# A change to a kernel

A Trainium2 kernel in Tile for eight cores. Each change is traced through the code before it is run; then its result is given, and at the end why.

## The inputs

From the reference program:

~~~python
kernel_name = 'mk_adj_resnorm_d2_adj_r2_6a0649'
~~~

The reference program's inputs, by name, type and shape, before any split over the cores:

~~~text
x: bfloat16 [2048, 256]
adj: bfloat16 [2048, 2048]
L1_gnn_W_sa: bfloat16 [256, 256]
L1_gnn_a_sa: bfloat16 [1, 512]
L1_gnn_W_gcnb: bfloat16 [256, 256]
L1_gnn_b_gcnb: bfloat16 [256]
L1_gnn_Wa: bfloat16 [1, 512]
L1_gnn_ba: bfloat16 [1]
L1_gnn_Wb: bfloat16 [1, 512]
L1_gnn_bb: bfloat16 [1]
~~~

## The kernel

This version passes the check below.

~~~python
from concourse import bass, mybir
from concourse.libnrt import PhysicalAddress, get_dma_mask_from_physical, logical_to_physical_core_id
F32 = mybir.dt.float32
BF16 = mybir.dt.bfloat16
ALU = mybir.AluOpType
ACT = mybir.ActivationFunctionType
ENG = mybir.EngineType
PSUM = bass.MemoryType.PSUM
GROUPS = [list(range(8))]
BIG = 1e30
D = 256
def input_shard_spec():
    return {"adj": (("core_a", "core_b", "hbm"), None)}
def kernel(tc, ins, outs):
    nc = tc.nc
    x, adj = ins["x"], ins["adj"]
    W_sa, a_sa = ins["L1_gnn_W_sa"], ins["L1_gnn_a_sa"]
    W_g, b_g = ins["L1_gnn_W_gcnb"], ins["L1_gnn_b_gcnb"]
    Wa, ba, Wb, bb = ins["L1_gnn_Wa"], ins["L1_gnn_ba"], ins["L1_gnn_Wb"], ins["L1_gnn_bb"]
    out = outs[0]
    V, S, G, T = nc.vector, nc.scalar, nc.gpsimd, nc.tensor
    AX = mybir.AxisListType.X
    with tc.tile_pool(name="c", bufs=1) as cp, tc.tile_pool(name="w", bufs=2) as wp, tc.tile_pool(
        name="ps", bufs=1, space=PSUM
    ) as pp, tc.manual_schedule(engines={ENG.PE, ENG.DVE, ENG.Activation, ENG.SP, ENG.Pool}):
        a0c = [cp.tile([128, 512], BF16, name=f"a0c{c}") for c in range(4)]
        a1h = [cp.tile([128, 1024], BF16, name=f"a1h{c}") for c in range(2)]
        a_nat = [[a[:] for a in a0c], [a1h[c // 2][:, (c % 2) * 512 : (c % 2 + 1) * 512] for c in range(4)]]
        m_nat = [[cp.tile([128, 512], BF16, name=f"m_nat{t}{c}") for c in range(4)] for t in range(2)]
        x_sb = [cp.tile([128, 4, 257], BF16, name=f"x_sb{c}") for c in range(4)]
        x_loc = cp.tile([128, 2, D], BF16, name="x_loc")
        wsa = cp.tile([128, 2, D], BF16, name="wsa")
        wsaT = cp.tile([128, 2, D], BF16, name="wsaT")
        wg = cp.tile([128, 2, 258], BF16, name="wg")
        wr2 = cp.tile([128, 2, 2], BF16, name="wr2")
        bg_row = cp.tile([1, 258], BF16, name="bg_row")
        a_row = cp.tile([1, 512], BF16, name="a_row")
        a_rep = cp.tile([128, 4, 128], BF16, name="a_rep")
        ones_m = cp.tile([128, 128], BF16, name="ones_m")
        ident = cp.tile([128, 128], BF16, name="ident")
        eps = cp.tile([128, 2], F32, name="eps")
        NH = cp.tile([128, 1], F32, name="NH")
        warm = cp.tile([128, 512], BF16, name="warm")
        dummy = cp.tile([128, 1], F32, name="dummy")
        at = cp.tile([128, 16, 256], BF16, name="at")
        nt = cp.tile([128, 16, 256], BF16, name="nt")
        edge = cp.tile([128, 16, 256], BF16, name="edge")
        eraw = cp.tile([128, 4, 2, 256], BF16, name="eraw")
        sl_sb = cp.tile([128, 256], F32, name="sl_sb")
        et = cp.tile([128, 16, 256], BF16, name="et")
        x1p = [cp.tile([128, 258], BF16, name=f"x1p{t}") for t in range(2)]
        x1a = [cp.tile([128, 8, 130], BF16, name=f"x1a{t}") for t in range(2)]
        x1b = [cp.tile([128, 8, 128], BF16, name=f"x1b{t}") for t in range(2)]
        x1t = cp.tile([128, 2, 256], BF16, name="x1t")
        sr = [cp.tile([128, 8, 1], F32, name=f"sr{t}") for t in range(2)]
        nsr = [cp.tile([128, 8, 1], F32, name=f"nsr{t}") for t in range(2)]
        msr = [cp.tile([128, 8, 1], F32, name=f"msr{t}") for t in range(2)]
        csr = [cp.tile([128, 8, 1], F32, name=f"csr{t}") for t in range(2)]
        th = cp.tile([128, 2, 2], F32, name="th")
        sg = cp.tile([128, 2, 2], F32, name="sg")
        den = cp.tile([128, 2], F32, name="den")
        rden = cp.tile([128, 2], F32, name="rden")
        ca = cp.tile([128, 2], F32, name="ca")
        wl_rep = cp.tile([128, 2, 128], BF16, name="wl_rep")
        pe = cp.tile([128, 2], F32, name="pe")
        uA = cp.tile([128, 2, 256], BF16, name="uA")
        uE = cp.tile([128, 2, 256], BF16, name="uE")
        o_loc = [cp.tile([128, D], BF16, name=f"o_loc{t}") for t in range(2)]
        og = [cp.tile([128, 8, D], BF16, name=f"og{t}") for t in range(2)]
        V.memset(warm[:], 0.0)
        for c in range(4):
            V.memset(x_sb[c][:, :, 256:257], 1.0)
        V.memset(eps[:], 1e-5)
        V.memset(NH[:], -0.5)
        V.memset(og[1][:], 0.0)
        xv = x.rearrange("(c q p) d -> c p q d", p=128, q=4)
        def load_a0(eng, c):
            eng.dma_start(a_nat[0][c], adj[0:128, c * 512 : (c + 1) * 512])
        def load_a1(eng, c):
            eng.dma_start(a1h[c][:], adj[128:256, c * 1024 : (c + 1) * 1024])
        def load_x(eng, c):
            eng.dma_start(x_sb[c][:, :, 0:256], xv[c])
        load_a0(nc.sync, 0)
        load_a0(S, 2)
        load_a0(nc.sync, 1)
        load_a0(S, 3)
        S.activation(dummy[:], eps[:, 0:1], ACT.Sqrt)
        load_a1(nc.sync, 0)
        load_a1(nc.sync, 1)
        load_x(nc.sync, 0)
        load_x(nc.sync, 1)
        nc.sync.dma_start(wsa[:], W_sa.rearrange("(k p) d -> p k d", p=128))
        load_x(nc.sync, 2)
        load_x(nc.sync, 3)
        pid = nc.sync.partition_id()
        nc.sync.dma_start(x_loc[:], x[bass.ds(pid * 256, 256), :].rearrange("(t p) d -> p t d", t=2))
        G.dma_start(a_row[:], a_sa[:, :])
        G.memset(ident[:], 1.0)
        G.affine_select(
            out=ident[:], in_=ident[:], pattern=[[1, 128]], compare_op=ALU.is_equal, fill=0.0, base=0,
            channel_multiplier=-1,
        )
        G.memset(ones_m[:], 1.0)
        G.memset(og[0][:], 0.0)
        coll = tc.collective(
            replica_groups=GROUPS,
            shared_outs=[x1a[0][:], x1b[0][:], x1a[1][:], x1b[1][:], og[0][:], og[1][:]], sems=5,
        )
        cc = coll.__enter__()
        nc.sync.dma_start(wg[:, :, 0:256], W_g.rearrange("(k p) d -> p k d", p=128))
        with nc.allow_non_contiguous_dma(reason="tiny"):
            for n, W in ((0, Wa), (1, Wb)):
                wv = W.rearrange("o (h k p) -> (o p) h k", p=128, k=2)
                nc.sync.dma_start(wg[:, :, 256 + n], wv[:, 0, :])
                nc.sync.dma_start(wr2[:, :, n], wv[:, 1, :])
            nc.sync.dma_start(bg_row[:, 0:256], b_g.rearrange("(o n) -> o n", o=1))
            nc.sync.dma_start(bg_row[:, 256:257], ba.rearrange("(o n) -> o n", o=1))
            nc.sync.dma_start(bg_row[:, 257:258], bb.rearrange("(o n) -> o n", o=1))
        def bank(name, tag="tr", dt=F32):
            return pp.tile([128, 512], dt, name=name, tag=tag, bufs=5 if tag == "tr" else 1)
        def warmup(n, w):
            for _ in range(n):
                T.matmul(w, warm[:, 0:128], warm[:, 0 : w.shape[-1]], start=True, stop=True, skip_group_check=True)
        trs, trs_at = {}, {}
        def a_tr(t, g, tag="tr", eng=S):
            tr = bank(f"tr{t}{g}", tag)
            trs[t, g] = tr
            for q in range(4):
                T.matmul(
                    tr[:, q * 128 : (q + 1) * 128], a_nat[t][g][:, q * 128 : (q + 1) * 128], ident[:],
                    start=(q == 0), stop=(q == 3), skip_group_check=True,
                )
            js, sl = slice(4 * g, 4 * g + 4), slice(t * 128, (t + 1) * 128)
            trs_at[t, g] = lambda e: (e.copy if e is S else e.tensor_copy)(
                at[:, js, sl], tr[:].rearrange("p (q i) -> p q i", q=4)
            )
            if eng is not None:
                trs_at[t, g](eng)
        def m_tr(t, g, eng):
            tr = trs[t, g]
            for q in range(4):
                T.matmul(
                    tr[:, q * 128 : (q + 1) * 128], m_nat[t][g][:, q * 128 : (q + 1) * 128], dg[t][:],
                    start=False, stop=(q == 3), skip_group_check=True,
                )
            js, sl = slice(4 * g, 4 * g + 4), slice(t * 128, (t + 1) * 128)
            src = tr[:].rearrange("p (q i) -> p q i", q=4)
            if eng is S:
                S.copy(nt[:, js, sl], src)
            else:
                V.tensor_copy(nt[:, js, sl], src)
        def mm1(t, g):
            for q in range(4):
                j = 4 * g + q
                T.matmul(
                    acc[t][:, 0:257], nt[:, j, t * 128 : (t + 1) * 128], x_sb[g][:, q, :],
                    start=(j == 0), stop=(j == 15),
                )
        cn = [cp.tile([128, 4], F32, name=f"cn{t}") for t in range(2)]
        dg = [cp.tile([128, 128], BF16, name=f"dg{t}") for t in range(2)]
        rr = [cp.tile([128, 1], F32, name=f"rr{t}") for t in range(2)]
        def count(t, c):
            V.tensor_scalar(
                out=m_nat[t][c][:], in0=a_nat[t][c], scalar1=0.0, scalar2=0.0, op0=ALU.is_gt, op1=ALU.add,
                accum_out=cn[t][:, c : c + 1],
            )
        def ratio(t):
            cj = wp.tile([128, 4], F32, name="cj")
            cm = wp.tile([128, 1], F32, name="cm")
            V.tensor_scalar(
                out=cj[:], in0=cn[t][:], scalar1=2.5e-25, scalar2=0.0, op0=ALU.max, op1=ALU.add, accum_out=cm[:]
            )
            G.tensor_tensor(out=rr[t][:], in0=cm[:], in1=NH[:], op=ALU.pow)
        def diag(t):
            V.tensor_scalar(out=dg[t][:], in0=ident[:], scalar1=rr[t][:], scalar2=None, op0=ALU.mult)
        def big(t, g, eng=V):
            js, sl = slice(4 * g, 4 * g + 4), slice(t * 128, (t + 1) * 128)
            if g >= 2:
                eng.tensor_scalar(
                    out=edge[:, js, sl], in0=at[:, js, sl], scalar1=0.0, scalar2=None, op0=ALU.not_equal
                )
            else:
                eng.tensor_scalar(
                    out=edge[:, js, sl], in0=at[:, js, sl], scalar1=0.0, scalar2=BIG, op0=ALU.is_equal, op1=ALU.mult
                )
        def ln1(t, fill=()):
            fill = list(fill)
            w = wp.tile([128, D], F32, name="w")
            deg = acc[t][:, 256:257]
            V.scalar_tensor_tensor(
                out=w[:], in0=x_loc[:, t, :], scalar=deg, in1=acc[t][:, 0:256], op0=ALU.mult, op1=ALU.add
            )
            e2 = wp.tile([128, 1], F32, name="e2")
            V.tensor_scalar(out=e2[:], in0=deg, scalar1=deg, scalar2=1e-5, op0=ALU.mult, op1=ALU.mult)
            st = wp.tile([128, 6], F32, name="st")
            mv = wp.tile([128, 2], F32, name="mv")
            V.bn_stats(out=st[:], in_=w[:])
            if fill:
                fill.pop(0)()
            V.bn_aggr(out=mv[:], in_=st[:])
            sd = wp.tile([128, 1], F32, name="sd")
            S.activation(sd[:], mv[:, 1:2], ACT.Sqrt, bias=e2[:])
            dot = wp.tile([128, 1], F32, name="dot")
            junk = wp.tile([128, D], F32, name="junk")
            V.scalar_tensor_tensor(
                out=junk[:], in0=w[:], scalar=mv[:, 0:1], in1=mi[:, 0:256], op0=ALU.subtract, op1=ALU.mult,
                accum_out=dot[:],
            )
            rs = wp.tile([128, 1], F32, name="rs")
            V.reciprocal(rs[:], sd[:])
            V.tensor_scalar(out=x1p[t][:, 0:1], in0=dot[:], scalar1=rs[:], scalar2=None, op0=ALU.mult)
            V.tensor_scalar(
                out=x1p[t][:, 2:258], in0=w[:], scalar1=mv[:, 0:1], scalar2=rs[:], op0=ALU.subtract, op1=ALU.mult
            )
            V.scalar_tensor_tensor(
                out=x1p[t][:, 1:2], in0=dot[:], scalar=rs[:], in1=x1p[t][:, 0:1], op0=ALU.mult, op1=ALU.subtract
            )
        incs = {}
        def send(s, dst, src):
            incs[s] = incs.get(s, 0) + cc.remote_dma_broadcast_einops(
                dst, src, remote_sem=cc.sems[s], repeat="R p f -> S p R f"
            )
        def left_a(t):
            sl = slice(t * 128, (t + 1) * 128)
            tx = bank("tx", dt=BF16)
            for k in range(2):
                T.transpose(tx[:, k * 128 : (k + 1) * 128], x1p[t][:, 2 + k * 128 : 130 + k * 128], ident[:])
            (S.copy if t == 0 else V.tensor_copy)(x1t[:, :, sl], tx[:, 0:256].rearrange("p (k i) -> p k i", k=2))
        def left_b(t):
            for k in range(2):
                T.matmul(
                    mi[:, 256 + t * 128 : 384 + t * 128], wl_rep[:, k, :], x1t[:, k, t * 128 : (t + 1) * 128],
                    start=(k == 0), stop=(k == 1), skip_group_check=True,
                )
        wps = bank("wps", "acc0")
        warmup(4, wps[:])
        warmup(1, wps[:, 0:128])
        arp = bank("arp", "acc0")
        for g in (0, 2, 1, 3):
            a_tr(0, g)
            count(0, g)
        ratio(0)
        for b in range(4):
            T.matmul(
                arp[:, b * 128 : (b + 1) * 128], a_row[0:1, b * 128 : (b + 1) * 128], ones_m[0:1, :],
                start=(b == 0), stop=(b == 3), skip_group_check=True,
            )
        S.copy(a_rep[:], arp[:].rearrange("p (q i) -> p q i", q=4))
        count(1, 0)
        diag(0)
        big(0, 0, G)
        a_tr(1, 0, eng=None)
        a_tr(1, 1, "mi", eng=None)
        count(1, 1)
        count(1, 2)
        a_tr(1, 2, "acc1", eng=None)
        m_tr(0, 0, S)
        m_tr(0, 1, V)
        m_tr(0, 2, S)
        m_tr(0, 3, S)
        count(1, 3)
        ratio(1)
        big(0, 1, G)
        acc = [bank("acc0", "acc0"), None]
        mm1(0, 0)
        a_tr(1, 3, eng=None)
        trs_at[1, 0](V)
        trs_at[1, 1](V)
        trs_at[1, 2](S)
        mm1(0, 1)
        wtp = bank("wtp", "tr", BF16)
        for b in range(2):
            for k in range(2):
                T.transpose(
                    wtp[:, (2 * b + k) * 128 : (2 * b + k + 1) * 128], wsa[:, k, b * 128 : (b + 1) * 128], ident[:]
                )
        trs_at[1, 3](S)
        S.copy(wsaT[:], wtp[:].rearrange("p (b d) -> p b d", b=2))
        mm1(0, 2)
        diag(1)
        big(1, 0)
        big(1, 1)
        m_tr(1, 0, V)
        mm1(0, 3)
        m_tr(1, 1, S)
        m_tr(1, 2, S)
        m_tr(1, 3, S)
        big(1, 2)
        big(1, 3)
        acc[1] = bank("acc1", "acc1")
        mi = bank("mi", "mi")
        for b in range(2):
            T.matmul(mi[:, 0:256], a_rep[:, 2 + b, :], wsaT[:, b, :], start=(b == 0), stop=(b == 1))
        big(0, 2)
        ln1(0, [lambda: big(0, 3)])
        mm1(1, 0)
        mm1(1, 1)
        mm1(1, 2)
        mm1(1, 3)
        send(0, x1a[0][:], x1p[0][:, 0:130])
        send(1, x1b[0][:], x1p[0][:, 130:258])
        left_a(0)
        wlp = bank("wlp")
        for k in range(2):
            for b in range(2):
                T.matmul(
                    wlp[:, k * 128 : (k + 1) * 128], wsaT[:, b, k * 128 : (k + 1) * 128], a_rep[:, b, :],
                    start=(b == 0), stop=(b == 1),
                )
        S.copy(wl_rep[:], wlp[:, 0:256].rearrange("p (k d) -> p k d", k=2))
        UE = [bank("UE0"), bank("UE1")]
        fbs = [bank("fb0"), bank("fb1")]
        for t in range(2):
            T.matmul(fbs[t][:, 0:258], ones_m[0:1, :], bg_row[:], start=True, stop=False, skip_group_check=True)
        left_b(0)
        warmup(2, UE[0][:])
        UA = bank("UA", "acc0")
        def xs(t, r, k):
            return x1a[t][:, r, 2:130] if k == 0 else x1b[t][:, r, :]
        def mma(t, k, r):
            T.matmul(
                UA[:, k * 256 : (k + 1) * 256], xs(t, r, k), at[:, 2 * r + t, :],
                start=(t == 0 and r == 0 and k == 0), stop=(t == 1 and r == 7), skip_group_check=True,
            )
        def mme(t, h, r):
            for k in range(2):
                T.matmul(
                    UE[h][:, k * 128 : (k + 1) * 128], xs(t, r, k), et[:, 2 * r + t, h * 128 : (h + 1) * 128],
                    start=(t == 0 and r == FIRST and k == 0), stop=False, skip_group_check=True,
                )
        def mmr(t, h, r):
            T.matmul(
                slc[:, 2 + h : 3 + h], et[:, 2 * r + t, h * 128 : (h + 1) * 128], ones_m[:, 0:1], start=False,
                stop=False, skip_group_check=True,
            )
        FIRST = 0
        def escale(t):
            V.tensor_tensor(out=sr[t][:], in0=x1a[t][:, :, 0:1], in1=x1a[t][:, :, 1:2], op=ALU.add)
        def escale2(t):
            V.tensor_scalar(out=nsr[t][:], in0=sr[t][:], scalar1=-0.01, scalar2=None, op0=ALU.mult)
            V.tensor_scalar(out=msr[t][:], in0=sr[t][:], scalar1=-1.0, scalar2=None, op0=ALU.mult)
            V.tensor_scalar(out=csr[t][:], in0=sr[t][:], scalar1=1.0 / 0.99, scalar2=None, op0=ALU.mult)
        def escore(t, r):
            j = 2 * r + t
            sc = wp.tile([128, 256], F32, name="sc", bufs=4)
            V.scalar_tensor_tensor(
                out=sc[:], in0=mi[:, 256:512], scalar=sr[t][:, r, :], in1=edge[:, j, :], op0=ALU.add, op1=ALU.max
            )
            S.activation(et[:, j, :], sc[:], ACT.Exp, bias=nsr[t][:, r, :], scale=-0.99)
        def escore2(t, r):
            sc = wp.tile([128, 2, 256], F32, name="sc2", bufs=2)
            for q in range(2):
                V.tensor_scalar(
                    out=sc[:, q, :], in0=sl_sb[:], scalar1=msr[t][:, r + q, :], scalar2=csr[t][:, r + q, :],
                    op0=ALU.max, op1=ALU.add,
                )
            er = eraw[:, 2 * t + r // 2 - 2, :, :]
            S.activation(er, sc[:], ACT.Exp, scale=-0.99)
            js = slice(2 * r + t, 2 * r + t + 3, 2)
            G.tensor_tensor(out=et[:, js, :], in0=er, in1=edge[:, js, :], op=ALU.mult)
        cc.wait_inc(cc.sems[0], incs[0], acquire=[x1a[0][:]])
        cc.wait_inc(cc.sems[1], incs[1], acquire=[x1b[0][:]])
        for r in range(8):
            mma(0, 0, r)
        ln1(1)
        S.activation(dummy[:], eps[:, 0:1], ACT.Exp)
        send(2, x1a[1][:], x1p[1][:, 0:130])
        send(2, x1b[1][:], x1p[1][:, 130:258])
        cc.wait_inc(cc.sems[2], incs[2], acquire=[x1a[1][:], x1b[1][:]])
        left_a(1)
        escale(0)
        for r in range(3):
            mma(0, 1, r)
        left_b(1)
        for r in range(3, 8):
            mma(0, 1, r)
        escale2(0)
        S.copy(sl_sb[:], mi[:, 256:512])
        for r in range(4):
            escore(0, r)
        slc = bank("slc", "acc1")
        for t in range(2):
            for k in range(2):
                T.matmul(
                    slc[:, t : t + 1], x1t[:, k, t * 128 : (t + 1) * 128], wl_rep[:, k, 0:1],
                    start=(t == 0 and k == 0), stop=(k == 1), skip_group_check=True,
                )
        escale(1)
        escore2(0, 4)
        escale2(1)
        escore2(0, 6)
        S.activation(pe[:], slc[:, 0:2], ACT.Exp, scale=0.01)
        for t in range(2):
            for k in range(2):
                T.matmul(
                    fbs[t][:, 256:258], x1t[:, k, t * 128 : (t + 1) * 128], wr2[:, k, :], start=False, stop=False,
                    skip_group_check=True,
                )
        for r in range(2):
            for h in range(2):
                mme(0, h, r)
                mmr(0, h, r)
        for k in range(2):
            for r in range(8):
                mma(1, k, r)
        escore2(1, 4)
        S.copy(uA[:], UA[:].rearrange("p (k i) -> p k i", k=2))
        escore2(1, 6)
        for r in range(2, 8):
            for h in range(2):
                mme(0, h, r)
                mmr(0, h, r)
        escore(1, 0)
        escore(1, 1)
        t1s = []
        for t in range(2):
            sl = slice(t * 128, (t + 1) * 128)
            for k in range(2):
                T.matmul(
                    fbs[t][:, 0:258], uA[:, k, sl], wg[:, k, :], start=False, stop=(k == 1), skip_group_check=True
                )
            S.activation(th[:, t, :], fbs[t][:, 256:258], ACT.Tanh, scale=0.5)
        escore(1, 2)
        escore(1, 3)
        V.tensor_scalar(out=sg[:], in0=th[:], scalar1=0.5, scalar2=0.5, op0=ALU.mult, op1=ALU.add)
        for t in range(2):
            t1 = wp.tile([128, D], F32, name="t1")
            V.tensor_scalar(out=t1[:], in0=fbs[t][:, 0:256], scalar1=sg[:, t, 1:2], scalar2=None, op0=ALU.mult)
            t1s.append(t1)
        for r in (4, 5, 6, 7, 0, 1):
            for h in range(2):
                mme(1, h, r)
                mmr(1, h, r)
        mme(1, 0, 2)
        for r in (2, 3):
            for h in range(2):
                mmr(1, h, r)
        mme(1, 0, 3)
        mme(1, 1, 2)
        mme(1, 1, 3)
        fas, y2s, mvs, rss = [], [None, None], [None, None], [None, None]
        for t in range(2):
            sl = slice(t * 128, (t + 1) * 128)
            S.copy(uE[:, :, sl], UE[t][:, 0:256].rearrange("p (k i) -> p k i", k=2))
            fa = bank("fa")
            for k in range(2):
                T.matmul(fa[:, 0:256], uE[:, k, sl], wsa[:, k, :], start=(k == 0), stop=(k == 1))
            fas.append(fa)
        V.scalar_tensor_tensor(out=den[:], in0=pe[:], scalar=1e-5, in1=slc[:, 2:4], op0=ALU.mult, op1=ALU.add)
        V.reciprocal(rden[:], den[:])
        V.tensor_tensor(out=ca[:], in0=rden[:], in1=sg[:, :, 0], op=ALU.mult)
        def mix(t):
            t2 = wp.tile([128, D], F32, name="t2")
            V.scalar_tensor_tensor(
                out=t2[:], in0=fas[t][:, 0:256], scalar=ca[:, t : t + 1], in1=t1s[t][:], op0=ALU.mult, op1=ALU.add
            )
            t3 = wp.tile([128, D], F32, name="t3")
            S.activation(t3[:], t2[:], ACT.Tanh, scale=0.5)
            y2s[t] = t3
        def moments(t):
            y2 = wp.tile([128, D], F32, name="y2")
            V.scalar_tensor_tensor(
                out=y2[:], in0=y2s[t][:], scalar=0.5, in1=x1p[t][:, 2:258], op0=ALU.mult, op1=ALU.add
            )
            y2s[t] = y2
            st = wp.tile([128, 6], F32, name="st2")
            mv = wp.tile([128, 2], F32, name="mv2")
            V.bn_stats(out=st[:], in_=y2[:])
            V.bn_aggr(out=mv[:], in_=st[:])
            mvs[t] = mv
            rs = wp.tile([128, 1], F32, name="rs2")
            rss[t] = rs
            if t == 0:
                v = wp.tile([128, 1], F32, name="v2")
                V.tensor_scalar(out=v[:], in0=mv[:, 1:2], scalar1=1e-5, scalar2=None, op0=ALU.add)
                G.tensor_tensor(out=rs[:], in0=v[:], in1=NH[:], op=ALU.pow)
            else:
                sd = wp.tile([128, 1], F32, name="sd2")
                S.activation(sd[:], mv[:, 1:2], ACT.Sqrt, bias=eps[:, 0:1])
                V.reciprocal(rs[:], sd[:])
        def finish(t):
            V.tensor_scalar(
                out=o_loc[t][:], in0=y2s[t][:], scalar1=mvs[t][:, 0:1], scalar2=rss[t][:], op0=ALU.subtract,
                op1=ALU.mult,
            )
        mix(0)
        moments(0)
        mix(1)
        S.activation(dummy[:], eps[:, 0:1], ACT.Sqrt)
        finish(0)
        moments(1)
        finish(1)
        for arm in tc.SwitchCoreId([ENG.Pool]):
            me = arm.logical % 8
            dst = logical_to_physical_core_id(arm.logical - me, arm.node_id_4, trn_type="TRN2")
            pa = PhysicalAddress.from_phys(dst, node_id=arm.node_id_4)
            mask = get_dma_mask_from_physical(arm.pa.phys % 128, dst)
            for t in range(2):
                cc.remote_dma(
                    og[t][:, me, :], o_loc[t][:], remote_sem=cc.sems[3 + t], pid=pa.pnc, routing_id=pa.rid,
                    dma_engine_mask=mask,
                )
            if me == 0:
                total = 0
                for r in range(8):
                    src = logical_to_physical_core_id(arm.logical - me + r, arm.node_id_4, trn_type="TRN2")
                    total += bin(get_dma_mask_from_physical(src, dst)).count("1")
                for t in range(2):
                    cc.wait_inc(cc.sems[3 + t], total, acquire=[og[t][:]])
        coll.__exit__(None, None, None)
        ov = out.rearrange("(r t p) d -> t p r d", p=128, t=2)
        for t in range(2):
            nc.sync.dma_start(ov[t], og[t][:])
~~~

## The check

Each version is built for the chip and then run in the instruction-level simulator with its race detector on. The run must end, and the outputs must be finite and agree with the reference within bounds. A version can fail by a data race, a semaphore race, a deadlock, NaN or inf, wrong values, a read of memory that it has not written, or a refusal by the build. The simulator fills memory that was never written with NaN and refuses most reads of bytes that still belong to an earlier tile. Tile gives a tile its slot at its first write; tiles of one tag take their slots in the order in which the code first writes them, while other ready work may be reordered; a deadlock over slots is found when the kernel is built.

## Change 1, to the kernel above

~~~diff
--- before.py
+++ after.py
@@ -261,6 +261,7 @@
         count(1, 3)
         ratio(1)
         big(0, 1, G)
+        big(1, 0, G)
         acc = [bank("acc0", "acc0"), None]
         mm1(0, 0)
         a_tr(1, 3, eng=None)
@@ -278,21 +279,21 @@
         S.copy(wsaT[:], wtp[:].rearrange("p (b d) -> p b d", b=2))
         mm1(0, 2)
         diag(1)
-        big(1, 0)
-        big(1, 1)
+        big(0, 2)
+        big(0, 3)
+        big(1, 2)
         m_tr(1, 0, V)
-        mm1(0, 3)
         m_tr(1, 1, S)
         m_tr(1, 2, S)
+        mm1(0, 3)
         m_tr(1, 3, S)
-        big(1, 2)
+        big(1, 1)
         big(1, 3)
         acc[1] = bank("acc1", "acc1")
         mi = bank("mi", "mi")
         for b in range(2):
             T.matmul(mi[:, 0:256], a_rep[:, 2 + b, :], wsaT[:, b, :], start=(b == 0), stop=(b == 1))
-        big(0, 2)
-        ln1(0, [lambda: big(0, 3)])
+        ln1(0)
         mm1(1, 0)
         mm1(1, 1)
         mm1(1, 2)
@@ -376,8 +377,6 @@
             mma(0, 1, r)
         escale2(0)
         S.copy(sl_sb[:], mi[:, 256:512])
-        for r in range(4):
-            escore(0, r)
         slc = bank("slc", "acc1")
         for t in range(2):
             for k in range(2):
@@ -385,11 +384,14 @@
                     slc[:, t : t + 1], x1t[:, k, t * 128 : (t + 1) * 128], wl_rep[:, k, 0:1],
                     start=(t == 0 and k == 0), stop=(k == 1), skip_group_check=True,
                 )
+        escore(0, 0)
+        S.activation(pe[:], slc[:, 0:2], ACT.Exp, scale=0.01)
+        for r in range(1, 4):
+            escore(0, r)
         escale(1)
         escore2(0, 4)
         escale2(1)
         escore2(0, 6)
-        S.activation(pe[:], slc[:, 0:2], ACT.Exp, scale=0.01)
         for t in range(2):
             for k in range(2):
                 T.matmul(
~~~

### Trace

1. Hunks in the diff's order.
 - Hunk 1 adds `big(1, 0, G)` after `big(0, 1, G)`: a Pool read of `at[:, 0:4, 128:256]` and write of `edge[:, 0:4, 128:256]`.
 - Hunk 2 removes the Vector `big(1, 0)`, moves `big(0, 2)`, `big(0, 3)` and `big(1, 2)` up, moves `big(1, 1)` down, puts `mm1(0, 3)` after `m_tr(1, 2, S)`, and empties the fill list of `ln1(0)`.
 - Hunks 3 and 4 move `escore(0, 0..3)` behind the `slc` matmuls and move the `pe` activation up behind `escore(0, 0)`. They touch `slc` (tag acc1), `mi`, `sc` (bufs=4) and `et`.

2. Hunk 1, operands of the new instruction. With t=1, g=0, `js` is 0:4 and `sl` is 128:256. Because g < 2, the form is `is_equal` with 0.0, then `mult` by BIG. Both operands are SBUF bf16, so the rule that Pool has no PSUM access is not touched. The same form already runs on Pool for `big(0, 0, G)`.

3. Who writes `at[:, 0:4, 128:256]`? `a_tr(t, g)` builds `trs_at[t, g]`, the copy into `at[:, js, sl]`, and runs it only under `if eng is not None`. The call for this block is `a_tr(1, 0, eng=None)`, so the copy is stored and not issued there. It is issued by `trs_at[1, 0](V)`, which follows `mm1(0, 0)` and `a_tr(1, 3, eng=None)`.

4. Does another earlier write cover those bytes? The a_tr(0, g) calls for g = 0, 2, 1, 3 write columns 0:128 only, for j 0:4, 8:12, 4:8 and 12:16. No memset of `at` is printed, and `cp` gives `at` one slot of its own. Columns 128:256 of j 0..3 therefore have no writer before the added line.

5. Could the dependency tracking move the Vector copy ahead of the Pool read? Dependencies follow the order in which the code traces accesses. The Pool read comes first in the code, so the later `trs_at[1, 0](V)` is a write after read: it waits for the Pool read. That orders the pair the wrong way round, and rules out a race between them. Every schedule reads the bytes before they are written.

6. What does the read yield? The simulator has NaN there. NaN equal to 0.0 would come out as 0, so `edge` would hold 0 rather than BIG at non-edges. The Vector `big(1, 0)` that once rewrote the block is removed, so nothing mends it. If execution went on, `escore(1, 0)` and `escore(1, 1)`, like `escore(0, 0)` and `escore(0, 1)`, would take `max` with 0 in columns 128:256 and give finite but wrong weights. The read itself comes before any such value.

7. Hunk 2, the Vector moves. `big(0, 2)` and `big(0, 3)` read blocks copied by S early on. `big(1, 2)` follows `trs_at[1, 2](S)`. `big(1, 1)` follows `trs_at[1, 1](V)`, and `big(1, 3)` follows `trs_at[1, 3](S)`. Each of these has its writer printed above it. With an empty list, `if fill:` skips the pop in `ln1(0)`.

8. Hunk 2, `mm1(0, 3)`. It reads `nt` j 12..15, columns 0:128, written by `m_tr(0, 3, S)`, and closes the chain in acc0 with j=15. Between `mm1(0, 2)` and it, TensorE writes the banks of `trs[1, 0]`, `trs[1, 1]` (mi) and `trs[1, 2]` (acc1). None of them is acc0, so no `first_mm` clears its bits; the m_tr matmuls use `start=False` anyway. `m_tr(1, 3, S)` uses its own tr bank and needs only `dg[1]`. `acc[1]` is first written after all m_tr reads of acc1 are issued, so no cycle over slots appears.

9. Hunks 3 and 4. The `slc` matmuls need `x1t`, from left_a(0) and left_a(1), and `wl_rep`; none depends on `escore(0, r)`. The `pe` activation reads `slc[:, 0:2]` after those matmuls in code, and before the `mmr` writes to columns 2:4, so it sees finished sums. `sc` has four buffers, consumed in order by S. No cycle and no lost wait is seen.

10. Weighing: the added Pool read of `at[:, 0:4, 128:256]` precedes its only writer on every schedule. Everything else moved closes. The forecast is a failure met first as a read of never-written memory. Should the simulator let the NaN compare through, the lost BIG mask would show instead as wrong values, with a NaN report on the way as a lesser possibility.

Verdict before the run: it reads memory that it has not written, or goes out of bounds (chance of passing: 3 in 100).

### Result

The version read memory that it had not written, or went out of bounds.

~~~text
concourse.bass_interp.WorkerFailure: Worker process crashed during simulation: 1 (exit code 1), 2 (exit code 1), 3 (exit code 1), 4 (exit code 1), 5 (exit code 1), 6 (exit code 1), 7 (exit code 1), 8 (exit code 1)
Worker 1 raised RuntimeError: Attempt to read data for sbuf tensor at_137 (id: 38) accessed memory that's uninitialized
(The other workers' errors are in this exception's `raised`, and on stderr.)
~~~

## Trying a fix

Steps 3 to 5 found it: the tensor `at` of the message (`at_137`) is read by `big(1, 0, G)` in columns 128:256 of j 0..3 before `trs_at[1, 0](V)` writes them. The added line must follow that copy, still on Pool.

~~~diff
--- before.py
+++ after.py
@@ -262,9 +262,9 @@
         ratio(1)
         big(0, 1, G)
-        big(1, 0, G)
         acc = [bank("acc0", "acc0"), None]
         mm1(0, 0)
         a_tr(1, 3, eng=None)
         trs_at[1, 0](V)
+        big(1, 0, G)
         trs_at[1, 1](V)
         trs_at[1, 2](S)
~~~

The Pool read now follows its only writer in the code, so it waits for the Vector copy. That copy needs only the transposes of `a_tr(1, 0, eng=None)`, and Pool has already issued the `pow` of `ratio(1)` that `diag(1)` needs, so no cycle arises. No tile or slot is added. The moved `mm1(0, 3)` and `pe` lines were never reached by a run to the end and carry the remaining risk. Chance of passing: 93 in 100.

The patched version passed the check.

The pass confirms that the call's place was the fault and that the rest of change 1 holds in the simulator; the patched version was not run on a chip, and no hunk was tested alone. The patch cures: the Pool read now waits for its writer. It gives up only the earlier place on Pool; any later one before `escore(0, 0)` would also do. "needs only the transposes" is true of data alone: the copy also follows `count(1, 3)` on Vector.

## Why change 1 failed

Tile takes dependencies from the order in which the code traces accesses, so it makes a read wait for writes traced before it, not for writes traced after it. A stored copy counts where it is called, not where `a_tr` defines it. Before the change, `big(1, 0)` was traced after `diag(1)`, and so after `trs_at[1, 0](V)`, which protected it.

A chip would be harmed: by the code, Pool would compare leftover SBUF contents with 0.0, and nothing rewrites that part of `edge`.

The trace in hindsight. The forecast was right, and steps 3 to 5 decided it. Step 8 is too narrow in saying that `m_tr(1, 3, S)` "needs only `dg[1]`": it also reads `m_nat[1][3]`, written by `count(1, 3)`, and its bank must first be read by `trs_at[1, 3](S)`. Both stand earlier in the code, so the step's conclusion holds. The result settles step 10's doubt whether the NaN compare would be let through: the read was refused first. Step 6's lost-mask consequence was not reached. The patched version's pass agrees with steps 7 to 9 in the simulator.

To carry over. When an operation is moved earlier or to another engine and its input is filled by a stored closure such as `trs_at[1, 0]`, find the line that calls the closure, not the one that defines it, and check that it precedes the read.
